# A change to a kernel

A Trainium2 kernel in raw Bass. Each change is traced through the code before it is run; then its result is given, and at the end why.

## The inputs

From the reference program:

~~~python
kernel_name = 'mk_gps_d1_gnn_r8_19b7ab'
~~~

The reference program's inputs, by name, type and shape:

~~~text
x: float32 [2500, 256]
src: int32 [42500]
dst: int32 [42500]
edge_attr_18: float32 [42500, 18]
edge_attr_256: float32 [42500, 256]
edge_attr_54: float32 [42500, 54]
L0_gnn_w_f1a: float32 [54, 64]
L0_gnn_w_f1b: float32 [64, 256]
L0_gnn_w_f2a: float32 [18, 64]
L0_gnn_w_f2b: float32 [64, 256]
L0_gnn_c1_wl: float32 [256, 256]
L0_gnn_c1_bl: float32 [256]
L0_gnn_c1_wr: float32 [256, 256]
L0_gnn_c2_wl: float32 [256, 256]
L0_gnn_c2_bl: float32 [256]
L0_gnn_c2_wr: float32 [256, 256]
L0_gnn_lin1_w: float32 [256, 256]
L0_gnn_lin1_b: float32 [256]
L0_gnn_lin2_w: float32 [256, 256]
L0_gnn_lin2_b: float32 [256]
L0_gnn_cat_w: float32 [512, 256]
L0_gnn_cat_b: float32 [256]
L0_gnn_gn_w: float32 [256]
L0_gnn_gn_b: float32 [256]
L0_gnn_gn_ms: float32 [256]
L0_mix_wq: float32 [256, 256]
L0_mix_bq: float32 [256]
L0_mix_wk: float32 [256, 256]
L0_mix_bk: float32 [256]
L0_mix_wv: float32 [256, 256]
L0_mix_bv: float32 [256]
L0_mix_wo: float32 [256, 256]
L0_mix_bo: float32 [256]
L0_ffn_W_gat: float32 [256, 16]
L0_ffn_att_src: float32 [4, 4]
L0_ffn_att_dst: float32 [4, 4]
L0_ffn_b_gat: float32 [16]
L0_ffn_ln_gamma: float32 [16]
L0_ffn_ln_beta: float32 [16]
L0_ffn_W1: float32 [4, 256, 512]
L0_ffn_b1: float32 [4, 512]
L0_ffn_W2: float32 [4, 512, 256]
L0_ffn_b2: float32 [4, 256]
L0_ffn_edge_index: int32 [2, 131072]
~~~

## The kernel

This version passes the check below. Parts that the changes do not touch are left out, as marked.

~~~python
from contextlib import ExitStack
import numpy as np
import concourse.bass as bass
from concourse import mybir
ALU = mybir.AluOpType
ACT = mybir.ActivationFunctionType
F32 = mybir.dt.float32
BF16 = mybir.dt.bfloat16
I32 = mybir.dt.int32
AX = mybir.AxisListType.X
RMAX = bass.bass_isa.ReduceOp.max
P = 128
N = 2500
C = 256
NB = 125
T = N // NB
NW = 500
NC = N // NW
BW = NW // NB
E1 = 42500
CT = 7
CH = P * CT
NCH = 48
WIN = 64
DEPTH = 3
FA = 4 * 2500 + 4 * WIN
E2 = 131072
EC = E2 // P
HEADS, NEXP = 4, 4
HE = HEADS * NEXP
TS = HE + HEADS
TD = 2 * HEADS
G = 6
HG = 3
ROUNDS = NC * NEXP
SORTS = 4
KCAP = EC + 8
RB = 50
CNT = 52
CCOLS = CNT * ROUNDS
HID = 512
HM = HID // P
HALF = NW // 2
MAGIC = 12582912.0
EPS = 1e-5
class Steps:
    def __init__(self, eng, sem):
        self.eng, self.sem, self.base, self.k = eng, sem, 0, 0
    def did(self, ins):
        ins.then_inc(self.sem, 1)
        self.k += 1
    def settle(self):
        self.eng.wait_ge(self.sem, self.base + self.k)
    def then(self, ins):
        self.did(ins)
        self.settle()
    def restart(self, base):
        self.base, self.k = base, 0
def build(nc, x, src, dst, ea54, ea256, edges, wf1aT, wf1b, wlrT, lin, catw, vecs,
          wkv, bkv, wq, wo, wgat, atts, attd, bgat, lng, lnb,
          w1, b1, w2, b2, out):
    with ExitStack() as ctx:
        def sb(name, shape, dt=F32):
            return ctx.enter_context(nc.sbuf_tensor(name, shape, dt))
        def sem(name):
            return ctx.enter_context(nc.semaphore(name))
        psum = ctx.enter_context(nc.psum_tensor("psum", [P, 8, 512], F32))
        bank = [psum[:, i, :] for i in range(8)]
        xn_d = nc.dram_tensor("xn_rows", [N, C], F32).ap()
        tsrc_d = nc.dram_tensor("source_rows", [N, TS], F32).ap()
        tdst_d = nc.dram_tensor("dest_rows", [N, TD], F32).ap()
        agg_d = nc.dram_tensor("counts", [RB, RB], F32).ap()
# ... lines 73 to 75 left out
        ones = sb("ones", [P, P])
        iota = sb("iota", [P, P])
        hmask = sb("hmask", [P, P])
        stats = sb("stats", [P, T, 6])
# ... lines 80 to 83 left out
        NCOL = 14
        cols = sb("cols", [P, 2 * NCOL])
        b1c = sb("b1c", [P, NEXP * HM])
        fbias = sb("fbias", [P, 4])
        srt = sb("srt", [P, 8])
        small = sb("small", [P, 2 * NCH])
        ared = sb("ared", [P, 2 * NCH])
# ... lines 91 to 102 left out
        LOW = 20600
        low = sb("low", [P, LOW])
        HIGH = 15400
        high = sb("high", [P, HIGH])
        def cut(buf, off, *shape, dt=None):
            n = int(np.prod(shape))
            v = buf[:, off:off + n]
            if dt is not None:
                v = v.bitcast(dt)
                if dt == BF16:
                    shape = shape[:-1] + (shape[-1] * 2,)
            if len(shape) == 1:
                return v
            names = "abcd"[:len(shape)]
            return v.rearrange(f"p ({' '.join(names)}) -> p {' '.join(names)}",
                               **{c: s for c, s in zip(names[1:], shape[1:])})
        HTW = N + WIN
# ... lines 120 to 143 left out
        Y = cut(low, 0, T, NEXP, C)
# ... lines 145 to 155 left out
        HT = cut(high, o, 2, N)
        rows2 = cut(high, o, T, C); o += T * C
        ybuf = cut(high, o, NW); ysq = cut(high, o, NW); o += NW
        L = cut(high, o, 4, NW); o += 4 * NW
        esrc = cut(high, o, EC, dt=I32); ekey = cut(high, o, EC); o += EC
        edst = cut(high, o, EC, dt=I32); o += EC
        emask = cut(high, o, EC); o += EC
# ... lines 163 to 170 left out
        dG = cut(high, o, G, dt=I32); o += 8
        hi_ = cut(high, o, G); o += 8
        lo_ = cut(high, o, G); o += 8
        GA = cut(high, o, G, TS); o += G * TS
        GB = cut(high, o, G, TD); o += G * TD
        z = cut(high, o, G, HEADS); o += G * HEADS
        ez = cut(high, o, G, HEADS); o += G * HEADS
        V = cut(high, o, G, TS); o += G * TS
        OH = cut(high, o, G, T); o += G * T
# ... lines 180 to 182 left out
        attb = cut(high, o, 2 * HE); o += 2 * HE
        mx = cut(high, o, 16); o += 16
        mall = cut(high, o, 16); o += 16
        GATS = o
        o = 4096
        hid = [cut(high, o + i * HM * HALF, HM, HALF) for i in range(2)]; o += 2 * HM * HALF
        outer = [cut(high, o + i * HG * T * TS, HG, T, TS) for i in range(2)]; o += 2 * HG * T * TS
        assert o <= 4096 + T * C, o
        o = GATS
        lo1 = [cut(high, o + i * HG * P, HG, P) for i in range(2)]; o += 2 * HG * P
        oa = cut(high, o, CNT, RB // 2, dt=BF16); o += CNT * RB // 2
        ob = cut(high, o, CNT, RB // 2, dt=BF16); o += CNT * RB // 2
        zeros = cut(high, o, 400); o += 400
        assert o <= HIGH, o
        o = 0
        agg = cut(high, o, T, TS); o += T * TS
        f1 = cut(high, o, T, HE); o += T * HE
        f2 = cut(high, o, T, HE); o += T * HE
        es = cut(high, o, T, HEADS); o += T * HEADS
        el = cut(high, o, T, HEADS); o += T * HEADS
        cn = cut(high, o, T); o += T
        sc = cut(high, o, T, 4); o += T * 4
        rk = cut(high, o, T, 4); o += T * 4
        gg = cut(high, o, T, 4); o += T * 4
        cc = cut(high, o, 64); o += 64
        t1 = cut(high, o, T); o += T
        t2 = cut(high, o, T); o += T
        assert o <= 4096
        def col(i, mm):
            return cols[:, 2 * i + mm:2 * i + mm + 1]
        (CBL1, CBL2, CLB1, CLB2, CCAT, CGW, CGB, CGM, CBQ, CBO, CMU, CA, CBB, CVAR) = range(NCOL)
        s_x = sem("x_loaded")
        s_w = [sem(f"weights_loaded{i}") for i in range(3)]
        s_cst = sem("constants_made")
        s_pool = sem("pool_steps")
        s_vec = sem("vector_steps")
        s_act = sem("scalar_steps")
        s_fold = sem("folds_multiplied")
        s_foldc = sem("folds_copied")
        s_st = sem("stats_ready")
        s_sd = sem("deviation_ready")
        s_xn = sem("rows_normalised")
        s_xnd = sem("rows_stored")
        s_tp = sem("rows_transposed")
        s_tc = sem("transposes_copied")
        s_kv = sem("kv_multiplied")
        s_kvu = sem("kv_taken")
        s_km = sem("k_clipped")
        s_ke = sem("k_exponent")
        s_pk = sem("k_feature_ready")
        s_kvs = sem("kv_summed")
        s_bd = sem("kv_masked")
        s_q = sem("q_multiplied")
        s_qr = sem("q_taken")
        s_qm = sem("q_clipped")
        s_qe = sem("q_exponent")
        s_pq = sem("q_feature_ready")
        s_qn = sem("attention_multiplied")
        s_at = sem("attention_normalised")
        s_wo = sem("mix_multiplied")
        s_mix = sem("mix_taken")
        s_dl = sem("destinations_loaded")
        s_dm = sem("windows_measured")
        s_ar = sem("reduced_over_partitions")
        s_base = sem("window_bases_ready")
        s_gate = [sem(f"gate_loaded{i}") for i in range(DEPTH)]
        s_idx = [sem(f"indices_loaded{i}") for i in range(DEPTH)]
        s_feat = [sem(f"features_loaded{i}") for i in range(2)]
        s_gath = [sem(f"sources_gathered{i}") for i in range(DEPTH)]
        s_lin = sem("filters_multiplied")
        s_linf = sem("filters_taken")
        s_m1 = sem("first_messages_ready")
        s_msg = sem("messages_ready")
# ... lines 256 to 301 left out
        block = ctx.enter_context(nc.Block())
        def over(v, *shape):
            return v.unsqueeze(len(shape) - 1).broadcast_to(shape)
        @block.sync
        def _(sp):
# ... lines 307 to 352 left out
            sp.wait_ge(s_tb, 1)
            sp.dma_start(tsrc_d.rearrange("(t p) c -> p t c", p=NB), tab[0:NB, :, 0:TS]).then_inc(s_ts, 16)
            sp.wait_ge(s_tb, 2)
            sp.dma_start(tdst_d.rearrange("(t p) c -> p t c", p=NB), td[0:NB]).then_inc(s_ts, 16)
            sp.wait_ge(s_ts, 32)
            sp.dma_start(last[:, 0:TS], tsrc_d[N - 1, :].partition_broadcast(P)).then_inc(s_last, 16)
            for e in range(2, NEXP):
                sp.wait_ge(s_y, 2 + 2 * NC * (e - 1))
                sp.dma_start(W1s[e % 2], w1[e].rearrange("(k p) n -> p k n", p=P)).then_inc(s_w1[e % 2], 16)
                sp.dma_start(W2s[e % 2], w2[e].rearrange("(k p) n -> p k n", p=P)).then_inc(s_w1[e % 2], 16)
            sp.wait_ge(s_cst2, 1)
            sp.dma_start(agg_d, cc[0:RB, 0:RB]).then_inc(s_cd, 16)
            sp.wait_ge(s_cd, 16)
            sp.dma_start(cn[0:NB], agg_d.rearrange("a b -> (a b)").rearrange("(t p) -> p t", p=NB),
                         allow_slow_non_contiguous=True).then_inc(s_cl, 16)
            for g in range(NC):
                sp.wait_ge(s_fin, g + 1)
                sp.dma_start(out_v[:, BW * g:BW * g + BW, :], x_rows[0:NB, BW * g:BW * g + BW, :]).then_inc(s_o, 16)
            sp.wait_ge(s_o, 16 * NC)
        @block.gpsimd
        def _(pool):
            pool.memset(ident[:, :], 0.0).then_inc(s_pool, 1)
            pool.wait_ge(s_pool, 1)
            pool.affine_select(out=ident[:, :], in_=ident[:, :], compare_op=ALU.not_equal, fill=1.0, base=0,
                               pattern=[[-1, P]], channel_multiplier=1).then_inc(s_cst, 1)
            pool.iota(iota[:, :], pattern=[[1, P]], base=0, channel_multiplier=0,
                      allow_small_or_imprecise_dtypes=True).then_inc(s_cst, 1)
            pool.wait_ge(s_dm, 1)
            pool.partition_all_reduce(ared[:, :], small[:, :], P, RMAX).then_inc(s_ar, 1)
            pool.wait_ge(s_xnd, 16 * NC)
            pool.wait_ge(s_base, 1)
            npass = pool.value_load(celli[0:1, 0:1], min_val=1, max_val=N // WIN + 1)
            with pool.Fori(0, npass) as p:
                with pool.Fori(0, NCH // DEPTH) as i:
                    for j in range(DEPTH):
                        pool.wait_ge(s_idx[j], (p * (NCH // DEPTH) + i) * 16 + 16)
                        for t in range(CT):
                            pool.indirect_dma_start(
                                gath[j][:, t, :], None, xn_d,
                                bass.IndirectOffsetOnAxis(ap=srci[:, j, t:t + 1], axis=0)).then_inc(s_gath[j], 16)
            pool.wait_ge(s_dm, 2)
            pool.partition_all_reduce(ared[:, 0:1], small[:, 0:1], P, RMAX).then_inc(s_ar, 1)
            pool.wait_ge(s_tm, 1)
            pool.partition_all_reduce(mall[0:NB, 0:4], mx[0:NB, 0:4], NB, RMAX).then_inc(s_ar, 1)
            pool.wait_ge(s_ts, 32)
            rem = pool.value_load(celli[0:1, 2:3], min_val=1, max_val=(EC - G * ROUNDS) // G + 1)
            def gathers(r):
                pool.wait_ge(s_ki, r + 1)
                for t in range(G):
                    pool.indirect_dma_start(GA[:, t, :], None, tsrc_d,
                                            bass.IndirectOffsetOnAxis(ap=sI[:, t:t + 1], axis=0)).then_inc(s_gg, 16)
                    pool.indirect_dma_start(GB[:, t, :], None, tdst_d,
                                            bass.IndirectOffsetOnAxis(ap=dG[:, t:t + 1], axis=0)).then_inc(s_gg, 16)
            with pool.Fori(0, ROUNDS) as r:
                gathers(r)
            with pool.Fori(0, rem) as r:
                gathers(r + ROUNDS)
        @block.tensor
        def _(pe):
            pe.wait_ge(s_w[0], 16 * 6)
            pe.matmul(bank[0][0:54, 0:C], high[0:64, 0:54], high[0:64, 64:64 + C],
                      start=True, stop=True).then_inc(s_fold, 1)
            for w in range(4):
                for mm in range(2):
                    for k in range(2):
                        ins = pe.matmul(bank[1 + w][:, C * mm:C * mm + C], wlr[:, w, k, P * mm:P * mm + P],
                                        linw[:, w // 2, k, :], start=(k == 0), stop=(k == 1))
            ins.then_inc(s_fold, 1)
            for b in range(2):
                for mm in range(2):
                    for k in range(2):
                        ins = pe.matmul(bank[5][:, 2 * b + mm:2 * b + mm + 1], linw[:, b, k, P * mm:P * mm + P],
                                        col(CBL1 + b, k), start=(k == 0), stop=(k == 1))
            ins.then_inc(s_fold, 1)
            pe.wait_ge(s_cst, 1)
            def turn_rows(rows, ready0, used0):
                for g in range(NC):
                    pe.wait_ge(s_xn, ready0 + BW * (g + 1))
                    for k in range(2):
                        u = used0 + 2 * g + k
                        if u >= 4:
                            pe.wait_ge(s_tc, u - 3)
                        for b in range(BW):
                            ins = pe.transpose(bank[u % 4][:, NB * b:NB * b + NB],
                                               rows[0:NB, BW * g + b, P * k:P * k + P], ident[0:NB, 0:NB])
                        ins.then_inc(s_tp, 1)
# ... lines 439 to 441 left out
            def kv_sum(t):
                pe.wait_ge(s_pk, t + 1)
                for c in range(2):
                    ins = pe.matmul(bank[6 + c][:, 0:P + 1], kraw[0:NB, t % 2, P * c:P * c + P],
                                    vrow[0:NB, t % 2, c, :], start=(t == 0), stop=(t == T - 1))
                ins.then_inc(s_kvs, 1)
# ... lines 448 to 475 left out
                    for k in range(2):
                        ins = pe.matmul(bank[6 + mm][:, 0:NW], wo_s[:, k, P * mm:P * mm + P], att[:, k, :],
                                        start=(k == 0), stop=(k == 1))
                    ins.then_inc(s_wo, 1)
            pe.wait_ge(s_mix, 2 * NC)
            pe.wait_ge(s_base, 1)
            npass = pe.value_load(celli[0:1, 0:1], min_val=1, max_val=N // WIN + 1)
            def filters(q, use, j):
                pe.wait_ge(s_feat[j % 2], use * 16)
                for h, tiles in enumerate((range(0, 4), range(4, CT))):
                    pe.wait_ge(s_linf, q * 2 + (h + 1))
                    for t in tiles:
                        ins = pe.matmul(bank[2 + t // 2][:, C * (t % 2):C * (t % 2) + C],
                                        feat[j % 2][0:54, t, :], wf[0:54, :], start=True, stop=True)
                    ins.then_inc(s_lin, 1)
            def sums(q, j):
                pe.wait_ge(s_msg, q + 1)
                pe.wait_ge(s_acc, q + 1)
                for f in range(4):
                    buf = (gath if f < 2 else gate)[j % DEPTH]
                    for t in range(CT):
                        ins = pe.matmul(bank[j % 2][:, WIN * f:WIN * f + WIN], buf[:, t, P * (f % 2):P * (f % 2) + P],
                                        sel[j % 2][:, t, :], start=(t == 0), stop=(t == CT - 1))
                ins.then_inc(s_scat, 1)
            with pe.Fori(0, npass) as p:
                filters(p * NCH, p * (NCH // 2) + 1, 0)
                with pe.Fori(0, NCH // 6 - 1) as i:
                    for j in range(6):
                        filters(p * NCH + i * 6 + (j + 1), p * (NCH // 2) + i * 3 + ((j + 1) // 2 + 1), j + 1)
                        sums(p * NCH + i * 6 + j, j)
                for j in range(6):
                    c = NCH - 6 + j
                    if j < 5:
                        filters(p * NCH + (c + 1), p * (NCH // 2) + ((c + 1) // 2 + 1), j + 1)
                    sums(p * NCH + c, j)
            pe.wait_ge(s_acc, npass * NCH + 2)
            with pe.Fori(0, NC) as n:
                for b in range(2):
                    for mm in range(2):
                        u = 2 * b + mm
                        pe.wait_ge(s_da, n * 4 + (u + 1))
                        for k in range(2):
                            pe.matmul(bank[u][:, 0:NW], fw[:, 2 * b, k, P * mm:P * mm + P],
                                      hT[:, 2 * b + k, bass.ds(n * NW, NW)], start=(k == 0), stop=False)
                        for k in range(2):
                            ins = pe.matmul(bank[u][:, 0:NW], fw[:, 2 * b + 1, k, P * mm:P * mm + P],
                                            xT[:, k, bass.ds(n * NW, NW)], start=False, stop=(k == 1))
                        ins.then_inc(s_de, 1)
                pe.wait_ge(s_dL, n * 4 + 4)
                for mm in range(2):
                    pe.wait_ge(s_ct, n * 2 + (mm + 1))
                    for k in range(4):
                        ins = pe.matmul(bank[4 + mm][:, 0:NW], cat[:, k, P * mm:P * mm + P], L[:, k, :],
                                        start=(k == 0), stop=(k == 3))
                    ins.then_inc(s_cp, 1)
            pe.wait_ge(s_yT, 1)
            for t in range(T):
                if t >= 4:
                    pe.wait_ge(s_x1, t - 3)
                for k in range(2):
                    ins = pe.transpose(bank[t % 4][0:NB, P * k:P * k + P], mixT[:, k, NB * t:NB * t + NB], ident[:, :])
                ins.then_inc(s_yb, 1)
            pe.wait_ge(s_x1, T)
            turn_rows(rows2, T, 2 * NC)
            pe.wait_ge(s_tc, 4 * NC)
            pe.wait_ge(s_wg, 1)
            for t in range(T):
                for k in range(2):
                    ins = pe.matmul(bank[4][0:NB, 24 * t:24 * t + 24], xT[:, k, NB * t:NB * t + NB], wg[:, k, :],
                                    start=(k == 0), stop=(k == 1))
            ins.then_inc(s_tt, 1)
            pe.wait_ge(s_zero, 1)
            pe.matmul(bank[6][0:NB, 0:T * TS], zeros[:, 0:NB], zeros[:, 0:T * TS], start=True, stop=True,
# ... lines 549 to 553 left out
            def edge_sums(r):
                for h in range(2):
                    pe.wait_ge(s_out, r * 2 + (h + 1))
                    for t in range(HG):
                        ins = pe.matmul(bank[6][0:NB, 0:T * TS], lo1[h][:, t, 0:NB],
                                        outer[h][:, t].rearrange("p a b -> p (a b)"), start=False, stop=True,
                                        skip_group_check=True)
                    ins.then_inc(s_sc, 1)
# ... lines 562 to 591 left out
        def _(act):
            act.sem_inc(s_linf, 2)
            act.sem_inc(s_lin, 4)
            act.sem_inc(s_scat, DEPTH)
            act.sem_inc(s_acc, 2)
            act.sem_inc(s_sc, 2)
            act.sem_inc(s_cs, 1)
            act.sem_inc(s_yt, 2)
            act.sem_inc(s_y, 2)
            act.sem_inc(s_h2, 4)
            act.sem_inc(s_da, 4)
            act.sem_inc(s_ct, 2)
            act.sem_inc(s_cp, 2)
            act.sem_inc(s_qn, 2)
            def deviation(k):
                act.wait_ge(s_st, k)
                act.activation(sd[0:NB, :], mv[0:NB, :, 1], ACT.Sqrt, bias=epsc[0:NB, :]).then_inc(s_sd, 1)
# ... lines 609 to 615 left out
            def turned(used0):
                for g in range(NC):
                    for k in range(2):
                        u = used0 + 2 * g + k
                        act.wait_ge(s_tp, u + 1)
                        act.copy(xT[:, k, NW * g:NW * g + NW], bank[u % 4][:, 0:NW]).then_inc(s_tc, 1)
# ... lines 622 to 660 left out
            def exponents(r):
                act.wait_ge(s_z, r + 1)
                act.activation(ez, z, ACT.Exp).then_inc(s_ez, 1)
# ... lines 664 to 686 left out
        def _(dve):
            st = Steps(dve, s_vec)
            TT, TS1, STT = dve.tensor_tensor, dve.tensor_scalar, dve.scalar_tensor_tensor
            st.did(dve.memset(epsc[:, :], EPS))
            st.did(dve.memset(hmask[:, :], 0.0))
            st.did(dve.memset(vrow[:, :, :, P:P + 1], 1.0))
            st.settle()
            for g in range(4):
                st.did(dve.memset(hmask[32 * g:32 * g + 32, 32 * g:32 * g + 32], 1.0))
            dve.wait_ge(s_dl, 16)
            st.then(dve.tensor_copy(drel[:, :, :], drel[:, :, :].bitcast(I32)))
            st.did(dve.tensor_reduce(small[:, 0:NCH], drel[:, :, :], AX, ALU.min))
            dve.tensor_reduce(small[:, NCH:2 * NCH], drel[:, :, :], AX, ALU.max)
            st.settle()
            dve.tensor_scalar(small[:, 0:NCH], small[:, 0:NCH], -1.0, None, ALU.mult).then_inc(s_dm, 1)
            def normalise(rows, out_rows, k):
                for t in range(T):
                    if k == 0:
                        dve.wait_ge(s_x, 16 * (t // BW + 1)) if t % BW == 0 and False else None
                    st.did(dve.bn_stats(stats[0:NB, t, :], rows[0:NB, t, :]))
                st.settle()
                for t in range(T):
                    ins = dve.bn_aggr(mv[0:NB, t, :], stats[0:NB, t, :])
# ... lines 710 to 719 left out
            dve.wait_ge(s_ar, 1)
            st.did(TT(drel[:, :, :], drel[:, :, :], over(ared[:, 0:NCH], P, NCH, CT), ALU.add))
            st.then(TT(small[:, 0:NCH], ared[:, NCH:2 * NCH], ared[:, 0:NCH], ALU.add))
            st.then(dve.tensor_reduce(cellf[:, 0:1], small[:, 0:NCH], AX, ALU.max))
            st.then(dve.tensor_copy(celli[:, 0:1], cellf[:, 0:1]))
            st.then(TS1(celli[:, 1:2], celli[:, 0:1], 6, None, ALU.arith_shift_right))
            st.did(TS1(celli[:, 0:1], celli[:, 1:2], 1.0, None, ALU.add))
            st.did(TS1(basef[:, :], ared[0:1, 0:NCH], -1.0, None, ALU.mult))
            st.settle()
            dve.tensor_copy(basei[:, :], basef[:, :]).then_inc(s_base, 1)
            dve.wait_ge(s_w[1], 16 * 5)
            def key_map(t):
                dve.wait_ge(s_ke, t + 1)
                STT(kraw[0:NB, t % 2, :], kraw[0:NB, t % 2, :], 0.0, kexp[0:NB, t % 2, :],
                    ALU.max, ALU.add).then_inc(s_pk, 1)
            for t in range(T):
                dve.wait_ge(s_kv, t + 1)
# ... lines 737 to 739 left out
                TT(vrow[0:NB, t % 2, :, 0:P], bank[4 + t % 2][0:NB, C:2 * C].rearrange("p (c n) -> p c n", c=2),
                   bkv_s[0:NB, C:2 * C].rearrange("p (c n) -> p c n", c=2), ALU.add).then_inc(s_kvu, 1)
                st.settle()
                TS1(kexp[0:NB, t % 2, :], kraw[0:NB, t % 2, :], 0.0, None, ALU.min).then_inc(s_km, 1)
                if t >= 1:
                    key_map(t - 1)
            key_map(T - 1)
            dve.wait_ge(s_kvs, T)
            st.settle()
            for c in range(2):
                st.did(TT(kvbd[:, c, 0, :], bank[6 + c][:, 0:P], hmask[:, :], ALU.mult))
                ins = TS1(kvbd[:, c, 1, :], hmask[:, :], bank[6 + c][:, P:P + 1], None, ALU.mult)
            ins.then_inc(s_bd, 1)
            dve.wait_ge(s_xnd, 16 * NC)
            v0 = st.k
            with dve.Fori(0, NC) as n:
                st.restart(n * 4 + v0)
                for c in range(2):
                    dve.wait_ge(s_qr, n * 2 + (c + 1))
                    TS1(qexp[:, c, :], qraw[:, c, :], 0.0, None, ALU.min).then_inc(s_qm, 1)
                for c in range(2):
                    dve.wait_ge(s_qe, n * 2 + (c + 1))
                    STT(qraw[:, c, :], qraw[:, c, :], 0.0, qexp[:, c, :], ALU.max, ALU.add).then_inc(s_pq, 1)
                for c in range(2):
                    dve.wait_ge(s_qn, n * 2 + (c + 3))
                    st.then(TS1(nrm[:, c, :], bank[3 + 2 * c][:, 0:NW], 1e-6, None, ALU.add))
                    st.then(dve.reciprocal(nrm[:, c, :], nrm[:, c, :]))
                    TT(att[:, c, :], bank[2 + 2 * c][:, 0:NW], nrm[:, c, :], ALU.mult).then_inc(s_at, 1)
            st.restart(v0 + 4 * NC)
            npass = dve.value_load(celli[0:1, 0:1], min_val=1, max_val=N // WIN + 1)
            dve.wait_ge(s_mix, 2 * NC)
            st.then(dve.memset(low[:, 0:4 * HTW], 0.0))
            dve.wait_ge(s_cst, 2)
            v0 = st.base + st.k
            halves = (slice(0, 4), slice(4, CT))
            banks = (psum[:, 2:4, :].rearrange("p b (t c) -> p (b t) c", c=C),
                     psum[:, 4:6, :].rearrange("p b (t c) -> p (b t) c", c=C)[:, 0:CT - 4, :])
            def chunk(p, c, use, j):
                d, q = j % DEPTH, p * NCH + c
                dve.wait_ge(s_scat, q + 2)
                TT(sel[j % 2], over(drel[:, bass.ds(c, 1), :].rearrange("p o t -> p (o t)"), P, CT, WIN),
                   iota[:, 0:WIN].unsqueeze(1).broadcast_to((P, CT, WIN)), ALU.is_equal)
                dve.wait_ge(s_gate[d], use * 16)
                for h, ts in enumerate(halves):
                    dve.wait_ge(s_lin, q * 2 + (h + 5))
                    TT(g1[:, ts, :], banks[h], gate[d][:, ts, :], ALU.mult).then_inc(s_linf, 1)
                dve.wait_ge(s_gath[d], use * (16 * CT))
                for h, ts in enumerate(halves):
                    dve.wait_ge(s_linf, q * 2 + (h + 3))
                    TT(gath[d][:, ts, :], g1[:, ts, :], gath[d][:, ts, :], ALU.mult).then_inc(s_m1, 1)
                for h, ts in enumerate(halves):
                    dve.wait_ge(s_m1, q * 2 + (h + 1))
                    ins = TT(gate[d][:, ts, :], gath[d][:, ts, :], gate[d][:, ts, :], ALU.mult)
                ins.then_inc(s_msg, 1)
            def add_window(p, c, j):
                q = p * NCH + c
                dve.wait_ge(s_scat, q + 4)
                dve.wait_ge(s_acc, q + 2)
                at = dve.value_load(basei[0:1, bass.ds(c, 1)], min_val=0, max_val=N)
                TT(hT[:, :, bass.ds(at, WIN)], hT[:, :, bass.ds(at, WIN)],
                   bank[j % 2][:, 0:4 * WIN].rearrange("p (f w) -> p f w", f=4), ALU.add).then_inc(s_acc, 1)
            U3 = NCH // DEPTH
            with dve.Fori(0, npass) as p:
                for j in range(6):
                    chunk(p, j, p * U3 + (j // DEPTH + 1), j)
                    if j:
                        add_window(p, j - 1, j - 1)
                with dve.Fori(1, NCH // 6) as i:
                    for j in range(6):
                        chunk(p, i * 6 + j, p * U3 + i * 2 + (j // DEPTH + 1), j)
                        add_window(p, i * 6 + (j - 1), j - 1)
                add_window(p, NCH - 1, NCH - 1)
                st.restart(v0 + p * 2)
                st.did(TS1(drel[:, :, :], drel[:, :, :], float(-WIN), None, ALU.add))
                st.then(TS1(basef[:, :], basef[:, :], float(WIN), float(N), ALU.add, ALU.min))
                dve.tensor_copy(basei[:, :], basef[:, :]).then_inc(s_nb, 1)
                dve.wait_ge(s_nb, p + 1)
            v0 = npass * 2 + v0
            st.restart(v0)
            dve.wait_ge(s_el, 32)
            st.did(dve.memset(shared[:, :], 0.0))
            st.then(TS1(emask, edst, float(N), None, ALU.is_lt))
            A, B = cnt_a[:, 0:EC], cnt_b[:, 0:EC]
            st.then(STT(A, esrc, float(N - 1), emask, ALU.is_ge, ALU.mult))
            st.did(TT(emask, emask, A, ALU.subtract))
            st.then(STT(ekey, edst, 4096.0, esrc, ALU.mult, ALU.add))
            st.did(STT(ekey, ekey, 1.0, emask, ALU.add, ALU.mult))
            dve.tensor_reduce(small[:, 0:1], emask, AX, ALU.add).then_inc(s_dm, 1)
            st.then(STT(B, edst, 1.0, A, ALU.add, ALU.mult))
            st.then(TS1(cnt_a, cnt_b, -0.5, 1.0 / RB, ALU.add, ALU.mult))
            st.then(TS1(cnt_a, cnt_a, -0.5, MAGIC, ALU.add, ALU.add))
            st.then(TS1(cnt_a, cnt_a, -MAGIC, None, ALU.add))
            st.then(STT(cnt_b, cnt_a, -float(RB), cnt_b, ALU.mult, ALU.add))
            st.then(TS1(cnt_b, cnt_b, -1.0, None, ALU.add))
            dve.wait_ge(s_ar, 2)
            S0 = 8 * SORTS * NC
            st.did(TS1(cellf[:, 1:2], ared[:, 0:1], 1.0 / 8, -(S0 - 7.5) / 8 - 0.5, ALU.mult, ALU.add))
            st.then(TS1(cellf[:, 2:3], ared[:, 0:1], 1.0 / G, -(G * ROUNDS - G + 0.5) / G - 0.5, ALU.mult, ALU.add))
            st.then(TS1(cellf[:, 1:3], cellf[:, 1:3], MAGIC, None, ALU.add))
            st.then(TS1(cellf[:, 1:3], cellf[:, 1:3], -MAGIC, 1.0, ALU.add, ALU.max))
            st.then(dve.tensor_copy(celli[:, 1:3], cellf[:, 1:3]))
            srem = dve.value_load(celli[0:1, 1:2], min_val=1, max_val=EC // 8 - SORTS * NC)
            v0 = v0 + st.k
            def sort_step(s):
                st.then(dve.max(srt[:, :], ekey))
                st.did(dve.match_replace(ekey, srt[:, :], ekey, 0.0))
                st.then(dve.tensor_copy(kbuf[:, bass.ds(s * 8, 8)], srt[:, :]))
            with dve.Fori(0, NC) as n:
                st.restart(n * (3 * SORTS) + v0)
                for u in range(4):
                    dve.wait_ge(s_da, n * 4 + (u + 5))
                    STT(L[:, u, :], L[:, u, :], 0.1, L[:, u, :], ALU.mult, ALU.max).then_inc(s_dL, 1)
                for s in range(SORTS):
                    sort_step(n * SORTS + s)
            v0 = v0 + 3 * SORTS * NC
            with dve.Fori(0, srem) as s:
                st.restart(s * 3 + v0)
                sort_step(s + SORTS * NC)
            v0 = srem * 3 + v0
            st.restart(v0)
            dve.wait_ge(s_ct, 2 * NC + 2)
            st.then(dve.tensor_reduce(cols[:, 2 * CA:2 * CA + 2], HT, AX, ALU.add))
            STT(cols[:, 2 * CMU:2 * CMU + 2], cols[:, 2 * CA:2 * CA + 2], -1.0 / N, cols[:, 2 * CGM:2 * CGM + 2],
                ALU.mult, ALU.mult).then_inc(s_gv, 1)
            dve.wait_ge(s_gv, 1)
            dve.wait_ge(s_gq, 1)
            st.then(dve.reciprocal(cols[:, 2 * CA:2 * CA + 2], cols[:, 2 * CVAR:2 * CVAR + 2]))
            st.then(TT(cols[:, 2 * CA:2 * CA + 2], cols[:, 2 * CA:2 * CA + 2], cols[:, 2 * CGW:2 * CGW + 2], ALU.mult))
            st.then(TT(cols[:, 2 * CBB:2 * CBB + 2], cols[:, 2 * CA:2 * CA + 2], cols[:, 2 * CMU:2 * CMU + 2], ALU.mult))
            st.then(TT(cols[:, 2 * CBB:2 * CBB + 2], cols[:, 2 * CBB:2 * CBB + 2], cols[:, 2 * CGB:2 * CGB + 2], ALU.add))
            for mm in range(2):
                st.did(TS1(HT[:, mm, :], HT[:, mm, :], col(CA, mm), col(CBB, mm), ALU.mult, ALU.add))
            st.settle()
            dve.wait_ge(s_mix, 2 * NC)
            TT(mixT, HT, mixT, ALU.add).then_inc(s_yT, 1)
            for t in range(T):
                dve.wait_ge(s_yb, t + 1)
                TT(x_rows[0:NB, t, :], bank[t % 4][0:NB, 0:C], x_rows[0:NB, t, :], ALU.add).then_inc(s_x1, 1)
            dve.wait_ge(s_x1, T)
            dve.wait_ge(s_yT, 1)
            normalise(x_rows, rows2, 1)
            dve.wait_ge(s_gl, 16 * 7)
            for i in range(2):
                for k in range(2):
                    st.did(TT(V.rearrange("p a b -> p (a b)")[:, (2 * i + k) * HE:(2 * i + k + 1) * HE], wg[:, k, 0:HE],
                              attb[:, HE * i:HE * i + HE], ALU.mult))
            st.settle()
            for i in range(2):
                for k in range(2):
                    ins = dve.tensor_reduce(wg[:, k, HE + 4 * i:HE + 4 * i + 4],
                                            V.rearrange("p a b -> p (a b)")[:, (2 * i + k) * HE:(2 * i + k + 1) * HE]
                                            .rearrange("p (h e) -> p h e", h=HEADS), AX, ALU.add)
            ins.then_inc(s_wg, 1)
            dve.memset(zeros, 0.0).then_inc(s_zero, 1)
            dve.wait_ge(s_tt, 1)
            dve.tensor_copy(tab[0:NB], bank[4][0:NB, 0:24 * T].rearrange("p (t c) -> p t c", t=T)).then_inc(s_tb, 1)
            dve.wait_ge(s_tb, 1)
            dve.tensor_reduce(mx[0:NB, 0:4], tab[0:NB, :, HE:TS].rearrange("p t h -> p h t"), AX, ALU.max).then_inc(s_tm, 1)
            st.did(dve.tensor_copy(td[0:NB, :, 0:4], tab[0:NB, :, TS:24]))
            dve.wait_ge(s_ar, 3)
            st.then(TT(td[0:NB, :, 4:8], tab[0:NB, :, TS:24],
                       mall[0:NB, 0:4].unsqueeze(1).broadcast_to((NB, T, 4)), ALU.add))
            STT(td[0:NB, :, 4:8], td[0:NB, :, 4:8], 0.2, td[0:NB, :, 4:8], ALU.mult, ALU.max).then_inc(s_tb, 1)
            dve.wait_ge(s_tb, 2)
            rem = dve.value_load(celli[0:1, 2:3], min_val=1, max_val=(EC - G * ROUNDS) // G + 1)
            def indices(r):
                st.then(TS1(kI, kbuf[:, bass.ds(r * G, G)], -1.0, None, ALU.add))
                st.did(TS1(sI, kI, 4095, None, ALU.bitwise_and))
                st.then(TS1(dI, kI, 12, None, ALU.arith_shift_right))
                st.did(TS1(sI, sI, float(N - 1), None, ALU.min))
                st.did(TS1(hi_, dI, 0.5, 1.0 / NB, ALU.add, ALU.mult))
                st.then(TS1(dG, dI, 0.0, None, ALU.max))
                dve.sem_inc(s_ki, 1) if False else None
                st.then(TS1(hi_, hi_, -0.5, MAGIC, ALU.add, ALU.add))
                st.then(TS1(hi_, hi_, -MAGIC, None, ALU.add))
                STT(lo_, hi_, -float(NB), dI, ALU.mult, ALU.add).then_inc(s_ki, 1)
            def edge_round(r, v, more):
                st.restart(v)
                dve.wait_ge(s_gg, r * (32 * G) + 32 * G)
                st.then(TT(z, GA[:, :, HE:TS], GB[:, :, 0:4], ALU.add))
                st.then(STT(z, z, 0.2, z, ALU.mult, ALU.max))
                TT(z, z, GB[:, :, 4:8], ALU.subtract).then_inc(s_z, 1)
                dve.wait_ge(s_ki, r + 1)
                TT(OH, over(hi_, P, G, T), iota[:, 0:T].unsqueeze(1).broadcast_to((P, G, T)), ALU.is_equal).then_inc(s_vec, 1)
                st.k += 1
                for h in range(2):
                    dve.wait_ge(s_sc, r * 2 + (h + 1))
                    st.did(TT(lo1[h][:, :, 0:NB], over(lo_[:, HG * h:HG * h + HG], P, HG, NB),
                              iota[:, 0:NB].unsqueeze(1).broadcast_to((P, HG, NB)), ALU.is_equal))
                dve.wait_ge(s_ez, r + 1)
                st.did(TT(V[:, :, 0:HE].rearrange("p t (h e) -> p t h e", h=HEADS),
                          GA[:, :, 0:HE].rearrange("p t (h e) -> p t h e", h=HEADS),
                          over(ez, P, G, HEADS, NEXP), ALU.mult))
                st.then(dve.tensor_copy(V[:, :, HE:TS], ez))
                k5 = st.k
                if more:
                    indices(r + 1)
                for h in range(2):
                    for t in range(HG):
                        pass
                    TT(outer[h], over(OH[:, HG * h:HG * h + HG, :], P, HG, T, TS),
                       V[:, HG * h:HG * h + HG, :].unsqueeze(2).broadcast_to((P, HG, T, TS)), ALU.mult).then_inc(s_out, 1)
                return st.k
            IK, RK = 8, 0
            dve.wait_ge(s_tp, 4 * NC)
            st.restart(v0 + st.k)
            indices(0)
            v0 = st.base + st.k
            per = 2 + 1 + 2 + 2 + IK
            for e in range(NEXP):
                with dve.Fori(0, NC) as n:
                    r = n + e * NC
                    got = edge_round(r, n * per + (v0 + e * NC * per if isinstance(v0, int) else v0 + e * NC * per), True)
                    assert got == per, got
                    dve.wait_ge(s_cs, r + 1)
                    TT(oa, over(cnt_a[:, bass.ds(r * CNT, CNT)], P, CNT, RB),
                       iota[:, 0:RB].unsqueeze(1).broadcast_to((P, CNT, RB)), ALU.is_equal)
                    TT(ob, over(cnt_b[:, bass.ds(r * CNT, CNT)], P, CNT, RB),
                       iota[:, 0:RB].unsqueeze(1).broadcast_to((P, CNT, RB)), ALU.is_equal).then_inc(s_cnt, 1)
                    for h in range(2):
                        dve.wait_ge(s_y, r * 2 + (h + 3))
                        TT(Y[0:NB, bass.ds(n * BW + 2 * h, 2), e, :], bank[4 + h][0:NB, :].rearrange("p (b c) -> p b c", b=2),
                           b2b[0:NB, C * e:C * e + C].unsqueeze(1).broadcast_to((NB, 2, C)), ALU.add).then_inc(s_yt, 1)
            v0 = v0 + ROUNDS * per
            dve.wait_ge(s_cs, ROUNDS + 1)
            dve.wait_ge(s_y, 2 * ROUNDS + 2)
            dve.tensor_copy(cc[0:RB, 0:RB], bank[7][0:RB, 0:RB]).then_inc(s_cst2, 1)
            with dve.Fori(0, rem) as r:
                edge_round(r + ROUNDS, r * per + v0, True) if False else edge_round(r + ROUNDS, r * per + v0, True)
            v0 = rem * per + v0
            st.restart(v0)
            dve.wait_ge(s_last, 16)
            R = slice(0, NB)
            st.did(TT(es[R], tab[R, :, HE:TS], tab[R, :, TS:24], ALU.add))
            st.then(TT(el[R], tab[R, :, TS:24], last[R, HE:TS].unsqueeze(1).broadcast_to((NB, T, 4)), ALU.add))
            st.did(STT(es[R], es[R], 0.2, es[R], ALU.mult, ALU.max))
            st.then(STT(el[R], el[R], 0.2, el[R], ALU.mult, ALU.max))
            st.did(TT(es[R], es[R], td[R, :, 4:8], ALU.subtract))
            TT(el[R], el[R], td[R, :, 4:8], ALU.subtract).then_inc(s_a1, 1)
            dve.wait_ge(s_sc, rem * 2 + (2 * ROUNDS + 2))
            st.did(dve.tensor_copy(agg[R], bank[6][R, 0:T * TS].rearrange("p (t c) -> p t c", t=T)))
            dve.wait_ge(s_ez, rem + (ROUNDS + 2))
            dve.wait_ge(s_cl, 16)
            st.did(TT(el[R], el[R], over(cn[R], NB, T, 4), ALU.mult))
            h4 = lambda v: v.rearrange("p t (h e) -> p t h e", h=HEADS)
            st.then(TT(h4(f1[R]), h4(tab[R, :, 0:HE]), over(es[R], NB, T, HEADS, NEXP), ALU.mult))
            st.did(TT(es[R], es[R], el[R], ALU.add))
            st.then(TT(h4(f2[R]), last[R, 0:HE].unsqueeze(1).broadcast_to((NB, T, HE)).rearrange("p t (h e) -> p t h e", h=HEADS),
                       over(el[R], NB, T, HEADS, NEXP), ALU.mult))
            st.did(TT(agg[R, :, 0:HE], agg[R, :, 0:HE], f1[R], ALU.add))
            st.then(TT(agg[R, :, HE:TS], agg[R, :, HE:TS], es[R], ALU.add))
            st.did(TT(agg[R, :, 0:HE], agg[R, :, 0:HE], f2[R], ALU.add))
            st.then(TS1(es[R], agg[R, :, HE:TS], 1e-16, None, ALU.add))
            st.then(dve.reciprocal(es[R], es[R]))
            st.then(TT(h4(f1[R]), h4(agg[R, :, 0:HE]), over(es[R], NB, T, HEADS, NEXP), ALU.mult))
            def by_value(i):
                return bgb[R, HE * i:HE * i + HE].unsqueeze(1).broadcast_to((NB, T, HE))
            st.then(TT(f1[R], f1[R], by_value(0), ALU.add))
            st.then(dve.tensor_reduce(t1[R], f1[R], AX, ALU.add))
            st.then(TS1(t1[R], t1[R], -1.0 / HE, None, ALU.mult))
            st.then(TT(f1[R], f1[R], over(t1[R], NB, T, HE), ALU.add))
            st.then(TT(f2[R], f1[R], f1[R], ALU.mult))
            st.then(dve.tensor_reduce(t2[R], f2[R], AX, ALU.add))
            TS1(sc[R, :, 0], t2[R], 1.0 / HE, None, ALU.mult).then_inc(s_a1, 1)
            dve.wait_ge(s_ez, rem + (ROUNDS + 3))
            st.then(dve.reciprocal(t1[R], sd[R, :]))
            st.then(TT(f1[R], f1[R], over(t1[R], NB, T, HE), ALU.mult))
            st.then(TT(f1[R], f1[R], by_value(1), ALU.mult))
            st.then(TT(f1[R], f1[R], by_value(2), ALU.add))
# ... lines 1009 to 1011 left out
            for i in range(4):
                for j in range(i + 1, 4):
                    st.then(TT(t2[R], sc[R, :, i], sc[R, :, j], ALU.is_ge))
                    st.did(TT(rk[R, :, j], rk[R, :, j], t2[R], ALU.add))
                    st.did(TT(rk[R, :, i], rk[R, :, i], t2[R], ALU.subtract))
                    st.settle()
            for i in range(4):
                st.did(TS1(rk[R, :, i], rk[R, :, i], float(3 - i), None, ALU.add))
            st.then(dve.tensor_reduce(t1[R], sc[R], AX, ALU.max))
            TT(gg[R], sc[R], over(t1[R], NB, T, 4), ALU.subtract).then_inc(s_a1, 1)
            dve.wait_ge(s_ez, rem + (ROUNDS + 4))
            st.then(STT(gg[R], rk[R], 1.5, gg[R], ALU.is_lt, ALU.mult))
            st.then(dve.tensor_reduce(t1[R], gg[R], AX, ALU.add))
            st.then(dve.reciprocal(t1[R], t1[R]))
            st.then(TT(gg[R], gg[R], over(t1[R], NB, T, 4), ALU.mult))
            dve.wait_ge(s_yt, 2 * ROUNDS + 2)
            for g in range(NC):
                for e in range(NEXP):
# ... lines 1030 to 1036 left out
                    if e < NEXP - 1:
                        st.settle()
def kernel(**a):
    import concourse.bacc as _bacc
    from concourse.bass_utils import run_bass_kernel_spmd as _run
    a = {k: np.asarray(v) for k, v in a.items()}
    EP = NCH * CH
    def pad(v, fill):
        return np.concatenate([v, np.full((EP - E1,) + v.shape[1:], fill, v.dtype)])
# ... lines 1046 to 1069 left out
    aps = {k[3:]: nc.dram_tensor(k, v.shape, mybir.dt.from_np(v.dtype), kind="ExternalInput").ap()
           for k, v in arrays.items()}
    out = nc.dram_tensor("out_rows", (N, C), F32, kind="ExternalOutput").ap()
# ... lines 1073 to 1076 left out
~~~

## The check

Each version is built for the chip and then run in the instruction-level simulator with its race detector on. The run must end, and the outputs must be finite and agree with the reference within bounds. A version can fail by a data race, a semaphore race, a deadlock, NaN or inf, wrong values, a read of memory that it has not written, or a refusal by the build. The simulator fills memory that was never written with NaN and refuses most reads of bytes that still belong to an earlier tile. The race detector takes semaphore waits and drains, with what follows from them, as order. Queue order serves between TensorE's matmuls and transposes, except in the row-tile case below; on another engine it does not order a compute instruction's write after an earlier compute instruction's read, whatever the distance. It also counts as data races, when nothing orders them, two engines on one PSUM bank and 32-partition quadrant, reads included; two matmuls from different row tiles of one tiling mode into one bank and quadrant; and two Pool instructions in which different Q7 cores both read or both write the same 16 partitions, the cores being counted from each operand's start partition. A wait on an engine's compute instruction covers its earlier compute instructions. Most reads of SBUF or PSUM bytes last written under another tensor's name are refused, padding included.

## Change 1, to the kernel above

~~~diff
--- before.py
+++ after.py
@@ -216,6 +216,8 @@
         s_cst = sem("constants_made")
         s_pool = sem("pool_steps")
         s_vec = sem("vector_steps")
+        s_vec2 = sem("vector_steps_second_half")
+        s_mark = sem("waits_passed")
         s_act = sem("scalar_steps")
         s_fold = sem("folds_multiplied")
         s_foldc = sem("folds_copied")
@@ -386,6 +388,7 @@
                 with pool.Fori(0, NCH // DEPTH) as i:
                     for j in range(DEPTH):
                         pool.wait_ge(s_idx[j], (p * (NCH // DEPTH) + i) * 16 + 16)
+                        pool.sem_inc(s_mark, 1)
                         for t in range(CT):
                             pool.indirect_dma_start(
                                 gath[j][:, t, :], None, xn_d,
@@ -398,6 +401,7 @@
             rem = pool.value_load(celli[0:1, 2:3], min_val=1, max_val=(EC - G * ROUNDS) // G + 1)
             def gathers(r):
                 pool.wait_ge(s_ki, r + 1)
+                pool.sem_inc(s_mark, 1)
                 for t in range(G):
                     pool.indirect_dma_start(GA[:, t, :], None, tsrc_d,
                                             bass.IndirectOffsetOnAxis(ap=sI[:, t:t + 1], axis=0)).then_inc(s_gg, 16)
@@ -509,6 +513,7 @@
                         filters(p * NCH + (c + 1), p * (NCH // 2) + ((c + 1) // 2 + 1), j + 1)
                     sums(p * NCH + c, j)
             pe.wait_ge(s_acc, npass * NCH + 2)
+            pe.sem_inc(s_mark, 1)
             with pe.Fori(0, NC) as n:
                 for b in range(2):
                     for mm in range(2):
@@ -795,6 +800,7 @@
                 q = p * NCH + c
                 dve.wait_ge(s_scat, q + 4)
                 dve.wait_ge(s_acc, q + 2)
+                dve.sem_inc(s_mark, 1)
                 at = dve.value_load(basei[0:1, bass.ds(c, 1)], min_val=0, max_val=N)
                 TT(hT[:, :, bass.ds(at, WIN)], hT[:, :, bass.ds(at, WIN)],
                    bank[j % 2][:, 0:4 * WIN].rearrange("p (f w) -> p f w", f=4), ALU.add).then_inc(s_acc, 1)
@@ -838,12 +844,16 @@
             st.then(TS1(cellf[:, 1:3], cellf[:, 1:3], MAGIC, None, ALU.add))
             st.then(TS1(cellf[:, 1:3], cellf[:, 1:3], -MAGIC, 1.0, ALU.add, ALU.max))
             st.then(dve.tensor_copy(celli[:, 1:3], cellf[:, 1:3]))
+            dve.sem_inc(s_mark, 1)
             srem = dve.value_load(celli[0:1, 1:2], min_val=1, max_val=EC // 8 - SORTS * NC)
             v0 = v0 + st.k
             def sort_step(s):
-                st.then(dve.max(srt[:, :], ekey))
+                st.did(dve.max(srt[:, :], ekey))
+                st.settle()
+                dve.sem_inc(s_mark, 1)
                 st.did(dve.match_replace(ekey, srt[:, :], ekey, 0.0))
                 st.then(dve.tensor_copy(kbuf[:, bass.ds(s * 8, 8)], srt[:, :]))
+                dve.sem_inc(s_mark, 1)
             with dve.Fori(0, NC) as n:
                 st.restart(n * (3 * SORTS) + v0)
                 for u in range(4):
@@ -855,8 +865,10 @@
             with dve.Fori(0, srem) as s:
                 st.restart(s * 3 + v0)
                 sort_step(s + SORTS * NC)
-            v0 = srem * 3 + v0
-            st.restart(v0)
+            st.restart(srem * 3 + v0)
+            st.settle()
+            dve.sem_inc(s_mark, 1)
+            st = Steps(dve, s_vec2)
             dve.wait_ge(s_ct, 2 * NC + 2)
             st.then(dve.tensor_reduce(cols[:, 2 * CA:2 * CA + 2], HT, AX, ALU.add))
             STT(cols[:, 2 * CMU:2 * CMU + 2], cols[:, 2 * CA:2 * CA + 2], -1.0 / N, cols[:, 2 * CGM:2 * CGM + 2],
@@ -942,9 +954,8 @@
                 return st.k
             IK, RK = 8, 0
             dve.wait_ge(s_tp, 4 * NC)
-            st.restart(v0 + st.k)
             indices(0)
-            v0 = st.base + st.k
+            v0 = st.k
             per = 2 + 1 + 2 + 2 + IK
             for e in range(NEXP):
                 with dve.Fori(0, NC) as n:
~~~

### Trace

1. Hunks in order.
 - Two semaphores are added: `s_vec2` and `s_mark`.
 - Pool: `pool.sem_inc(s_mark, 1)` after the `s_idx[j]` wait, and again after the `s_ki` wait in `gathers`.
 - TensorE: `pe.sem_inc(s_mark, 1)` after `pe.wait_ge(s_acc, npass * NCH + 2)`.
 - VectorE: `dve.sem_inc(s_mark, 1)` in `add_window` and before the `srem` load.
 - `sort_step`: `then` becomes `did` plus `settle`, with two more marks.
 - After the second sort loop: `st.restart(srem * 3 + v0)`, `st.settle()`, a mark, and `st = Steps(dve, s_vec2)`.
 - Before the edge rounds: `st.restart(v0 + st.k)` goes, and `v0 = st.base + st.k` becomes `v0 = st.k`.
 - No buffer, PSUM bank or shape changes.

2. `s_mark`. Can a wait be met by mixed increments from Pool, TensorE and VectorE? No printed line waits on `s_mark`, and lines outside the diff cannot know the new name. The increments therefore meet no wait and nothing clears them. The totals are modest: 48 per pass on Pool and 48 per pass on VectorE, plus one mark per gather round, two per sort step and three single marks. No printed code reads the value, so a semaphore race does not arise here.

3. Placement of the marks. Each added `sem_inc` stands behind a wait that was already there, and in front of an unchanged value load, indirect DMA, matmul or VectorE instruction. None replaces a wait. Example: `dve.wait_ge(s_acc, q + 2)` still precedes `at = dve.value_load(basei...)`. The PSUM skill page warns that an increment on a sequencer instruction signals no engine completion, but nothing relies on these marks for completion, so that hazard has no consumer.

4. `sort_step`. The old `st.then(dve.max(...))` is `did` followed by `settle`, which is what the new text spells out. The sequence is max with k+1 and a settle, `match_replace` with k+2, then `tensor_copy` with k+3 and a settle. Three increments per step match `3 * SORTS` in the first loop and `s * 3` in the second. The wait between `max` and its readers survives.

5. The switch point. At the end of the second loop `s_vec` holds `srem * 3 + v0`. `st.restart(srem * 3 + v0)` sets base to that and k to 0, and `st.settle()` waits for exactly that value, which the last `sort_step` has already reached. All counted VectorE work before the switch is therefore complete before counting restarts on another semaphore. Ordering across the switch holds.

6. The rebinding. Do the nested functions still use the old object? `normalise`, `indices` and `edge_round` name `st`, a variable of the enclosing VectorE function, so a call after the rebinding sees the new object. The earlier calls, such as the first `normalise`, were made with the old one. From here `did` increments `s_vec2`, and `settle` waits on `s_vec2` with base 0. Up to `indices(0)` each printed `did` adds one to the semaphore and one to k. `STT(...).then_inc(s_gv, 1)`-style instructions touch neither. Parts of `normalise` are left out; the steps below need only that it keeps the count balanced.

7. The start value of the edge rounds. `indices(0)` has eight counted instructions: kI, sI, dI, sI min, hi_, dG, and two `hi_` roundings. The final `STT(lo_, ...)` increments `s_ki` instead. After it, `v0 = st.k`; call this K, a Python integer. The last counted one, `st.then(TS1(hi_, hi_, -MAGIC, ...))`, waits for `s_vec2` >= K, so `s_vec2` stands at K. Base is 0, so dropping the old `st.base` term is consistent.

8. First edge round, e = 0, n = 0, r = 0. The constant is `per = 2 + 1 + 2 + 2 + IK` = 15, and v = 0 * 15 + K = K. `st.restart(v)` gives base K, k 0.
 - `st.then(TT(z, GA..., GB...))`: `s_vec2` = K+1, wait K+1, passes.
 - `st.then(STT(z, ...))`: `s_vec2` = K+2, wait K+2, passes.
 - `TT(z, ...).then_inc(s_z, 1)`: not counted.
 - The one-hot line ends `ALU.is_equal).then_inc(s_vec, 1)`, followed by `st.k += 1`. This line is not in the diff. It raises `s_vec`, the old semaphore, while k on the new object becomes 3. `s_vec2` stays at K+2.

9. Is the missing increment made up anywhere? Continuing:
 - Two `lo1` instructions with `st.did`: k = 5, `s_vec2` = K+4.
 - `st.did(TT(V[:, :, 0:HE]...))`: k = 6, `s_vec2` = K+5.
 - `st.then(dve.tensor_copy(V[:, :, HE:TS], ez))`: k = 7, `s_vec2` = K+6, then `settle` executes `wait_ge(s_vec2, K + 7)`.

 The only sources of `s_vec2` are `did` calls on the new object, all on VectorE, and every later one sits behind this wait in the same instruction stream. No other engine can raise it, because the name is new and appears in no other hunk. The value stays at K+6, so VectorE stops here.

10. Could K be understated, leaving a spare increment? K is `st.k`, raised once per `did`, which increments once. An increment made outside `did` would have to name `s_vec2`, and no line but the constructor does. Between the switch and `indices(0)` no printed code adds to `st.k` by hand or uses a runtime loop, so the two stay equal. There is no spare.

11. Does `assert got == per` catch this at build? It counts k only: 7 from the first part plus 8 from `indices(r + 1)` make 15, so the assertion holds and the program builds its wait without complaint.

12. Effects on the others. In round 0 VectorE never reaches `indices(1)` or `TT(outer[h], ...).then_inc(s_out, 1)`. Pool's next `gathers` waits for `s_ki` >= 2, which needs `indices(1)`. TensorE's `edge_sums(0)` waits for `s_out` >= 1. No increment can come from either, so the stall spreads rather than resolving. The hang guide in the Trainium skill describes this as an unsatisfiable semaphore wait.

13. Remaining places. Is anything met before the stall? The sort, GraphNorm-like column arithmetic and second `normalise` keep their settles, now on `s_vec2`. The stray `s_vec` increment from the one-hot line is met by no printed later wait on VectorE. Two more semaphores are added; the total cannot be formed because declarations are left out, but growth is two.

14. Weighing. Marks and the switch itself are sound. The one-hot instruction still credits `s_vec` while its count is charged to `s_vec2`, leaving the wait one short in the very first edge round on every schedule. The forecast is a hang at the `settle` after the `V` copy, with a small residual for hidden lines.

Verdict before the run: it deadlocks (chance of passing: 3 in 100).

### Result

The version deadlocked.

~~~text
DeadlockException: Deadlock detected!
simulate(): machine quiescent with 41 timeline(s) still parked — deadlock:
  core 0 I-1796: parked on SemWait { wait: SyncWait { sync_type: semaphore, id: 183, ant_name: Some("counts_ready"), wait_mode: sem_ge_reg, wait_value: None, wait_reg: Some("PE_tmp_1793") }, receive_overhead_ns: 29 }
  core 0 I-1813: p
~~~

## Trying a fix

Step 9 of the trace found the fault: `s_vec2` stays at K+6 before the wait for K+7. The parked TensorE wait on `counts_ready`, likely `s_cnt`, follows, since VectorE raises `s_cnt` only after `edge_round`. The message is cut after its first of 41 timelines.

~~~diff
--- before.py
+++ after.py
@@ -933,5 +933,5 @@
                 TT(z, z, GB[:, :, 4:8], ALU.subtract).then_inc(s_z, 1)
                 dve.wait_ge(s_ki, r + 1)
-                TT(OH, over(hi_, P, G, T), iota[:, 0:T].unsqueeze(1).broadcast_to((P, G, T)), ALU.is_equal).then_inc(s_vec, 1)
+                TT(OH, over(hi_, P, G, T), iota[:, 0:T].unsqueeze(1).broadcast_to((P, G, T)), ALU.is_equal).then_inc(s_vec2, 1)
                 st.k += 1
                 for h in range(2):
~~~

The one-hot instruction now raises the semaphore that `settle` reads, so each edge round adds 15 to `s_vec2`, matching `per`, and its last wait can be met in both edge loops. No wait, buffer or semaphore is added. What remains is a left-out line that names `s_vec` or restarts the count, or trouble with the unread `s_mark` that the stall hid. Both look unlikely. Chance of passing: 90 in 100.

The patched version passed the check.

The run confirms that crediting `s_vec2` on the one-hot line clears the deadlock; the patched version was not run on a chip. The patch cures the fault: the switch, the marks and the written-out settle in `sort_step` stay, and it gives up nothing. No other printed line raises `s_vec` by hand after the switch. The tie between the parked wait and `s_cnt` guessed at a left-out declaration.

## Why change 1 failed

The deciding rule is in the code: `did` pairs one increment with one count, and `settle` waits on the semaphore of its own `Steps` object. A line that does both by hand must name that semaphore. Before the change `st` held `s_vec`, so `then_inc(s_vec, 1)` and `st.k += 1` agreed. A chip would hang too: the Trainium skill's page on debugging hangs lists unsatisfiable semaphore waits as a cause. Not run there.

The trace in hindsight. The forecast was right, and steps 8 and 9 decided it. Recounted, `indices` has eight counted instructions, seven fall before its call, and 7 + 8 gives the asserted 15, so step 11 is right that the build stays silent. The 48 marks per pass on Pool (16 trips of 3) and on VectorE (5 + 42 + 1) also hold.

One step is false in part: step 13 puts the sort's settles on `s_vec2`, but both sort loops run before the rebinding and settle on `s_vec`. Step 3 is loose on one mark: the one after the second sort loop directly follows a `st.settle()` that the change adds. Neither touches the verdict.

Step 6 rested on left-out lines of `normalise`, and step 12 on the left-out call of `edge_sums`. The trace did not predict the name of the TensorE wait in the message, though that wait is consistent with the stalled VectorE. The pass of the patched version fits step 10, which finds no spare increment.

To carry over. When a step counter is rebound to a new semaphore, search all code that runs after it, functions defined earlier included, for increments or waits by hand that still name the old semaphore while the count belongs to the new one. An assertion on the count alone does not see them.
